# A change to a kernel

A Trainium2 kernel in raw Bass. Each change is traced through the code before it is run; then its result is given, and at the end why.

## The inputs

From the reference program:

~~~python
kernel_name = 'mk_decoder_preln_d1_seqx_r8_2d7449'
~~~

The reference program's inputs, by name, type and shape:

~~~text
x: float32 [2, 256, 512]
ctx_4096: float32 [2, 512, 512]
L0_attn_norm_w: float32 [512]
L0_attn_in_proj_w: float32 [18560, 512]
L0_attn_conv_w: float32 [10240, 4]
L0_attn_conv_b: float32 [10240]
L0_attn_dt_bias: float32 [128]
L0_attn_A_log: float32 [128]
L0_attn_Dp: float32 [128]
L0_attn_gnorm_w: float32 [8192]
L0_attn_out_proj_w: float32 [512, 8192]
L0_xattn_x1_scale: float32 [1]
L0_xattn_x1_zp: float32 [1]
L0_xattn_x2_scale: float32 [1]
L0_xattn_x2_zp: float32 [1]
L0_ffn_W_up: float32 [512, 512]
L0_ffn_gate_w: float32 [4, 512]
L0_ffn_expert_bias: float32 [4]
L0_ffn_lora_A: float32 [4, 8, 512]
L0_ffn_lora_B: float32 [4, 512, 8]
~~~

## The kernel

This version passes the check below. Parts that the changes do not touch are left out, as marked.

~~~python
from contextlib import ExitStack
import numpy as np
import concourse.bass as bass
from concourse import mybir
P = 128
D_MODEL = 512
KT = D_MODEL // P
TOK = 512
BLK = TOK // P
SEQS, SEQ = 2, 256
GROUPS = 8
PAIRS = 8
HEADS = 16
HD = 64
TILES = 2 * PAIRS + 2
CONVS = PAIRS + 2
WRING = 3
LEAD = 2
RING = 4
HALF = PAIRS // 2
TAPS = 4
PAD_TILES = 4
ROW = 32
EPS = 1e-5
MASKED = -1e30
EXPERTS, RANK = 4, 8
LORA = EXPERTS * RANK
ROUND = float(2 ** 23)
MID = 128.0
# ... lines 30 to 32 left out
ACT = mybir.ActivationFunctionType
ALU = mybir.AluOpType
AX_X = mybir.AxisListType.X
CREDIT = 2
O_CREDIT = 2 * BLK
A_CREDIT = BLK
def decoder_program(nc, x, w_in, conv_tab, d_tab, gn_tab, nw_tab, dtb_tab, alog_tab, w_out, ctx_in,
# ... lines 40 to 43 left out
    with ExitStack() as stack:
        def sem(name):
            return stack.enter_context(nc.semaphore(name))
# ... lines 47 to 49 left out
        def put(name, shape, dt, at=None):
            size = int(np.prod(shape[1:])) * (2 if dt == BF16 else 4)
            where = top[0] if at is None else at[0]
            t = nc.alloc_sbuf_tensor_at(name, shape, dt, offset=where)
            place[name] = where
            if at is None:
                top[0] = where + (size + 31) // 32 * 32
            else:
                at[0] = where + (size + 31) // 32 * 32
            return t
# ... lines 60 to 184 left out
        ps_p = [stack.enter_context(nc.psum_tensor(f"ps_p{i}", [P, TOK], F32)) for i in range(2)]
        ps_a = stack.enter_context(nc.psum_tensor("ps_a", [P, 2, TOK], F32))
        ps_t = stack.enter_context(nc.psum_tensor("ps_t", [P, TOK], F32))
        ps_y = stack.enter_context(nc.psum_tensor("ps_y", [P, TOK], F32))
        ps_o = stack.enter_context(nc.psum_tensor("ps_o", [P, TOK], F32))
        ps_x = stack.enter_context(nc.psum_tensor("ps_x", [P, TOK], F32))
# ... lines 191 to 283 left out
        def past(eng, s, count):
            if isinstance(count, int) and count < 1:
                return
            eng.wait_ge(s, count)
        def following(g, u, by):
            return (g + (u + by) // PAIRS, (u + by) % PAIRS)
        def exists(last, u, by):
            return not last or u + by < PAIRS
        def run_steps(eng, step):
            for u in range(HALF):
                step(0, u, False, True)
            with eng.Fori(0, GROUPS - 1) as g:
                for u in range(HALF, PAIRS):
                    step(g, u, False, False)
                for u in range(HALF):
                    step(g + 1, u, False, False)
            for u in range(HALF, PAIRS):
                step(GROUPS - 1, u, True, False)
        def hid_tile(u):
            return 2 + 2 * u
        def gate_tile(u):
            return 3 + 2 * u
        def conv_of(t):
            return t if t < 2 else 1 + t // 2
        def free_slot(g, u):
            return O_CREDIT + 2 * BLK * g - (BLK if u < HALF else 0)
        def turn_bank(k):
            return ps_t if k % 2 == 0 else ps_y
        def turn_bank_bf(k):
            return turn_bank(k)[:, 0:TOK // 2].bitcast(BF16)
        def bank_of(p, t):
            if isinstance(p, int) and p == 0 and t in (2, 3):
                return (ps_o, ps_x)[t - 2]
            return ps_p[t % 2]
# ... lines 318 to 321 left out
        def _(sp):
            def load_w(p, t):
                past(sp, w_lo_made, TILES * p + t - WRING + 1)
                sp.dma_start(w_raw[:, t % WRING, :],
                             w_in[bass.ds(TILES * p + t, 1)].rearrange("o p d -> p (o d)")
                             ).then_inc(w_in_s[t % WRING], 16)
            def load_wo(g, u):
                past(sp, wo_lo_made, CREDIT + PAIRS * g + u - 1)
                sp.dma_start(wo_raw[:, u % 2, :],
                             w_out[bass.ds(PAIRS * g + u, 1)].rearrange("o p d -> p (o d)")
                             ).then_inc(wo_in_s[u % 2], 16)
            def load_rows(g, u):
                past(sp, acs_spread, PAIRS * g + u - 1)
                for h in range(2):
                    sp.dma_start(rows[ROW * h:ROW * h + 2, u % 2, :].bitcast(F32),
                                 acs_rows[:, bass.ds(PAIRS * g + u, 1), h].rearrange("s o t -> s (o t)")
                                 ).then_inc(rows_in[u % 2], 16)
# ... lines 339 to 359 left out
            for t in range(2 + 2 * LEAD + WRING, 2 + 2 * LEAD + 5):
                load_w(0, t)
            def step(g, u, last, first):
                if exists(last, u, 2):
                    load_rows(*following(g, u, 2))
                if exists(last, u, LEAD):
                    load_w(*weights_ahead(g, u, 0))
                if exists(last, u, 2):
                    load_wo(*following(g, u, 2))
                if exists(last, u, LEAD):
                    load_w(*weights_ahead(g, u, 1))
                    if u == 5 and not last or u == 6:
                        load_w(*weights_ahead(g, u, 2))
            def weights_ahead(g, u, i):
                p, v = following(g, u, LEAD)
                t = hid_tile(v) + i - (1 if u == 6 else 0)
                return p, t + 5
# ... lines 377 to 391 left out
            sp.wait_ge(stored, 16 * BLK)
        @block.gpsimd
        def _(pool):
            nc.gpsimd.memset(half_f[:], -0.5).then_inc(pool_pre, 1)
            for ap in (ident, ident_bf):
                nc.gpsimd.memset(ap[:], 0.0).then_inc(pool_pre, 1)
            nc.gpsimd.memset(causal[:], 1.0).then_inc(pool_pre, 1)
            nc.gpsimd.memset(ones_f[:], 1.0).then_inc(pool_pre, 1)
            nc.gpsimd.memset(one_row[:], 1.0).then_inc(pool_pre, 1)
            pool.wait_ge(pool_pre, 6)
            for ap in (ident, ident_bf):
                nc.gpsimd.affine_select(out=ap[:], in_=ap[:], compare_op=ALU.not_equal, fill=1.0, base=0,
                                        pattern=[[-1, P]], channel_multiplier=1).then_inc(pool_pre, 1)
            nc.gpsimd.affine_select(out=causal[:], in_=causal[:], compare_op=ALU.is_ge, fill=0.0, base=0,
                                    pattern=[[1, P]], channel_multiplier=-1).then_inc(pool_pre, 1)
            pool.sem_inc(cdec_made, CREDIT)
            pool.sem_inc(y_lo_made, CREDIT)
            pool.wait_ge(vec_pre, V_VAR)
            nc.gpsimd.tensor_tensor(rstd_t[:], var_e[:], half_f[:], ALU.pow).then_inc(pool_pre, 1)
            pool.wait_ge(vec_pre, V_MS)
            nc.gpsimd.tensor_tensor(rms[:], ms_e[:], half_f[:], ALU.pow).then_inc(pool_pre, 1)
            for b in range(BLK):
                if b < 2:
                    pool.wait_ge(act_pre, A_HS + b)
                else:
                    pool.wait_ge(vec_pre, V_HS + b - 2)
                nc.gpsimd.tensor_tensor(acc[:, b, :], acc[:, b, :], xt[:, b, :], ALU.add
                                        ).then_inc(pool_pre, 1)
            def c_decayed(g, u):
                if u == 0:
                    pool.wait_ge(c_copied, g + 1)
                pool.wait_ge(e_made, PAIRS * g + u + 1)
                pool.wait_ge(y_made, CREDIT + PAIRS * g + u - 1)
                for h in range(2):
                    ins = nc.gpsimd.tensor_tensor(c_dec[:, u % 2, h], eacs[:, u % 2, h], c_cur[:], ALU.mult)
                ins.then_inc(cdec_made, 1)
            def low_part(g, u):
                pool.wait_ge(y_hi_made, PAIRS * g + u + 1)
                pool.wait_ge(o_made, free_slot(g, u))
                nc.gpsimd.tensor_tensor(y_lo[:, u, :], yg[:, u % 2, :], y_hi[:, u, :].bitcast(F32),
                                        ALU.subtract).then_inc(y_lo_made, 1)
            def norm(g):
                pool.wait_ge(ss_kept, g + 1)
                pool.wait_ge(o_added, A_CREDIT + 2 * BLK * g)
                nc.gpsimd.tensor_tensor(rstd_g[:], ss_g[:], half_f[:], ALU.pow).then_inc(rstd_made, 1)
            c_decayed(0, 0)
            def step(g, u, last, first):
                if exists(last, u, 1):
                    c_decayed(*following(g, u, 1))
                low_part(g, u)
                if u == 0 and not first:
                    norm(g - 1)
            run_steps(pool, step)
            norm(last_group)
            def inverse_deviation(i):
                b = slice(2 * (i % SEQS), 2 * (i % SEQS) + 2)
                pool.wait_ge(var_set, i + 1)
                nc.gpsimd.tensor_tensor(rstd_t[:, b], var_e[:, b], half_f[:, 0:2],
                                        ALU.pow).then_inc(rstd_set, 1)
            for i in range(SEQS):
                inverse_deviation(i)
            for i, (raw, hi, lo) in enumerate(((wz, wz_hi, wz_lo), (wup, wup_hi, wup_lo))):
                pool.wait_ge(f_hi_made, i + 1)
                nc.gpsimd.tensor_tensor(lo[:], raw[:], hi[:].bitcast(F32), ALU.subtract
                                        ).then_inc(f_lo_made, 1)
            for i in range(SEQS, 2 * SEQS):
                inverse_deviation(i)
        @block.scalar
        def _(act):
            act.sem_inc(ysq_made, CREDIT)
            act.sem_inc(prev_made, CREDIT)
            act.wait_ge(wdt_in, 16)
            nc.scalar.activation(wdt_hi[:], wdt_raw[:], ACT.Copy).then_inc(act_pre, 1)
            def hi_part(p, t):
                act.wait_ge(w_in_s[t % WRING], 96 * p + 16 * (t // WRING + 1))
                past(act, proj_made, TILES * p + t - WRING + 1)
                nc.scalar.activation(w_hi[:, t % WRING, :], w_raw[:, t % WRING, :],
                                     ACT.Copy).then_inc(w_hi_made, 1)
            act.wait_ge(pool_pre, G_CONST + 2)
            for b in range(2):
                act.wait_ge(vec_pre, V_ACC + b)
                nc.scalar.activation(hs[:, b, :], acc[:, b, :], ACT.Copy, scale=rms[:, b:b + 1]
                                     ).then_inc(act_pre, 1)
            hi_part(0, 0)
            act.wait_ge(tabs_in, 16 * 7)
            for k in range(KT):
                act.wait_ge(pe_pre, k + 1)
                nc.scalar.activation(h_hi[:, k, :], h_banks[k][:], ACT.Copy,
                                     scale=nw[:, k:k + 1]).then_inc(act_pre, 1)
            hi_part(0, 1)
            hi_part(0, 2)
            nc.scalar.activation(neg_a[:], alog[:], ACT.Exp).then_inc(act_pre, 1)
            act.wait_ge(pe_pre, PE_DT)
            nc.scalar.activation(dt_abs[:], ps_x[:], ACT.Abs, bias=dtb[:, 0:1]).then_inc(act_pre, 1)
            act.wait_ge(act_pre, A_ABS)
            nc.scalar.activation(ex[:], dt_abs[:], ACT.Exp, scale=-1.0).then_inc(act_pre, 1)
            def tap(p, t):
                i = conv_of(t)
                act.wait_ge(proj_made, TILES * p + t + 1)
                past(act, silu_made, CONVS * p + i - 1)
                nc.scalar.activation(cacc[:, i % 2].rearrange("c b t -> c (b t)"), bank_of(p, t)[:],
                                     ACT.Identity, bias=conv_g[:, i, TAPS:TAPS + 1],
                                     scale=conv_g[:, i, TAPS - 1:TAPS]).then_inc(tapped, 1)
            def tanh_conv(p, t):
                i = conv_of(t)
                act.wait_ge(conved, 3 * (CONVS * p + i) + 3)
                nc.scalar.activation(th[:, i % 2, :], cacc[:, i % 2].rearrange("c b t -> c (b t)"),
                                     ACT.Tanh).then_inc(conv_tanh, 1)
            def tanh_gate(p, u):
                act.wait_ge(proj_made, TILES * p + gate_tile(u) + 1)
                past(act, gate_made, PAIRS * p + u)
                nc.scalar.activation(thg[:], bank_of(p, gate_tile(u))[:], ACT.Tanh, scale=0.5).then_inc(gate_tanh, 1)
            def exp_rows(g, u):
                act.wait_ge(acs_spread, PAIRS * g + u + 1)
                act.wait_ge(cdec_made, CREDIT + PAIRS * g + u - 1)
                nc.scalar.activation(
                    eacs[:, u % 2], ps_a[:].rearrange("n h (b c i) -> n h b c i", b=SEQS, c=2)[:, :, :, 1, :],
                    ACT.Exp).then_inc(e_made, 1)
            def fall(g, u):
                if u == 0:
                    act.wait_ge(head_tabs, g + 1)
                act.wait_ge(acs_spread, PAIRS * g + u + 1)
                act.wait_ge(y_made, CREDIT + PAIRS * g + u - 1)
                for h in range(2):
                    for b in range(BLK):
                        ins = nc.scalar.activation(
                            decay[:, u % 2, h, b * P:(b + 1) * P], ps_a[:, h, b * P:(b + 1) * P], ACT.Relu,
                            scale=-1.0, bias=acs_g[:, b, 2 * u + h:2 * u + h + 1])
                ins.then_inc(fall_made, 1)
            def exp_decay(g, u):
                act.wait_ge(fall_made, PAIRS * g + u + 1)
                nc.scalar.activation(decay[:, u % 2], decay[:, u % 2], ACT.Exp, scale=-1.0
                                     ).then_inc(l_made, 1)
            def keep_state(g, u):
                act.wait_ge(state_made, CREDIT + PAIRS * g + u + 1)
                act.wait_ge(y_made, CREDIT + PAIRS * g + u - 1)
                nc.scalar.copy(prev[:, u % 2], ps_x[:, 0:2 * P].rearrange("n (b c) -> n b c", b=SEQS)
                               ).then_inc(prev_made, 1)
            def high_and_square(g, u):
                act.wait_ge(yg_made, PAIRS * g + u + 1)
                act.wait_ge(o_made, free_slot(g, u))
                nc.scalar.activation(y_hi[:, u, :], yg[:, u % 2, :], ACT.Copy).then_inc(y_hi_made, 1)
                act.wait_ge(ysum_made, CREDIT + PAIRS * g + u - 1)
                nc.scalar.activation(ysq[:, u % 2, :], yg[:, u % 2, :], ACT.Square).then_inc(ysq_made, 1)
            def hi_part_out(g, u):
                if u == 0:
                    act.wait_ge(out_tab_set, g + 1)
                act.wait_ge(wo_in_s[u % 2], 64 * g + 16 * (u // 2 + 1))
                act.wait_ge(o_made, free_slot(g, u))
                nc.scalar.activation(wo_hi[:, u, :], wo_raw[:, u % 2, :], ACT.Copy,
                                     scale=gn_g[:, u:u + 1]).then_inc(wo_hi_made, 1)
            def keep_bc(g):
                act.wait_ge(b_turned, g + 1)
                past(act, state_made, CREDIT + PAIRS * g)
                nc.scalar.copy(b_tok[:], ps_o[:, 0:2 * P].rearrange("n (b c) -> n b c", b=SEQS)
                               ).then_inc(btok_made, 1)
                act.wait_ge(silu_made, CONVS * g + 2)
                act.wait_ge(cdec_made, CREDIT + PAIRS * g)
                nc.scalar.copy(c_cur[:], c_t[:].rearrange("n (b c i) -> n b c i", b=SEQS, c=2)[:, :, 1, :]
                               ).then_inc(c_copied, 1)
            def keep_half(g, b):
                act.wait_ge(o_made, O_CREDIT + 2 * BLK * g + b + 1)
                nc.scalar.copy(o_part[:, b, :], ps_o[:]).then_inc(o_kept, 1)
            def context_scaled(q):
                act.wait_ge(scales_set, 1)
                act.wait_ge(ctx_in[q], 16)
                nc.scalar.activation(ctx_raw[:, q], ctx_raw[:, q], ACT.Relu, scale=inv[:, 1:2],
                                     bias=cst[:, 3:4]).then_inc(ctx_scaled, 1)
            def context_levels(q):
                act.wait_ge(ctx_rounded, q + 1)
                nc.scalar.activation(lvl2[:, q], ctx_raw[:, q], ACT.Identity, bias=unround[:, 0:1]
                                     ).then_inc(lvl2_made, 1)
            act.wait_ge(conv_tab_set, 1)
            for t in (0, 1):
                hi_part(0, t + WRING)
                tap(0, t)
            hi_part(0, 5)
            tanh_gate(0, 0)
            act.wait_ge(vec_pre, V_ACS)
            for b in range(SEQS):
                nc.scalar.activation(dtd_h[:, b, :], acs_h[:, 2 * b * P:(2 * b + 1) * P], ACT.Exp,
                                     scale=-1.0, bias=acs_h[:, (2 * b + 1) * P - 1:(2 * b + 1) * P]
                                     ).then_inc(act_pre, 1)
            act.wait_ge(pe_pre, PE_ACS_T)
            nc.scalar.activation(acs_all[:].rearrange("t b h -> t (b h)"), ps_y[:], ACT.Copy
                                 ).then_inc(act_pre, 1)
            act.wait_ge(pe_pre, PE_DT_T)
            nc.scalar.activation(dt_all[:].rearrange("t b h -> t (b h)"), ps_t[:], ACT.Copy
                                 ).then_inc(act_pre, 1)
            tanh_conv(0, 0)
            tanh_conv(0, 1)
            tap(0, 2)
            exp_rows(0, 0)
            hi_part(0, 6)
            tanh_conv(0, 2)
            fall(0, 0)
            keep_bc(0)
            exp_decay(0, 0)
            tap(0, 4)
            hi_part(0, 7)
            tanh_conv(0, 4)
            keep_state(0, 0)
            tanh_gate(0, 1)
            def step(g, u, last, first):
                near = exists(last, u, 1)
                ahead = exists(last, u, LEAD)
                p, v = following(g, u, LEAD)
                nxt = following(g, u, 1)
                if near:
                    exp_rows(*nxt)
                    fall(*nxt)
                if u == 7 and near:
                    keep_bc(nxt[0])
                if ahead:
                    hi_part(p, hid_tile(v) + 2 if u != 6 else 3)
                if u == 6 and not last:
                    tanh_conv(g + 1, 0)
                if near:
                    exp_decay(*nxt)
                hi_part_out(g, u)
                if last and u == 7:
                    context_scaled(0)
                high_and_square(g, u)
                if u == 6 and ahead:
                    tap(p, 1)
                    hi_part(p, 4)
                if ahead:
                    tap(p, hid_tile(v))
                if u == 6 and ahead:
                    tanh_conv(p, 1)
                    keep_state(*nxt)
                if ahead:
                    hi_part(p, hid_tile(v) + 3)
                    tanh_conv(p, hid_tile(v))
                if u >= HALF:
                    keep_half(g, u - HALF)
                if near and not (u == 6 and ahead):
                    keep_state(*nxt)
                if ahead:
                    tanh_gate(p, v)
                if u == 5 and not last:
                    hi_part(g + 1, 2)
                    act.wait_ge(conv_tab_set, g + 2)
                    tap(g + 1, 0)
            run_steps(act, step)
            context_levels(0)
            context_scaled(1)
            context_levels(1)
            def affine_stream(q):
                act.wait_ge(affine_set, q + 1)
                for b in (2 * q, 2 * q + 1):
                    nc.scalar.activation(n_t[:, b, :], acc[:, b, :], ACT.Identity, scale=aff[:, 0, b:b + 1],
                                         bias=aff[:, 1, b:b + 1]).then_inc(affine_made, 1)
            affine_stream(0)
            act.wait_ge(ffn_in, 80)
            act.wait_ge(o_made, O_CREDIT + 2 * BLK * GROUPS)
            for raw, hi in ((wz, wz_hi), (wup, wup_hi)):
                nc.scalar.activation(hi[:].rearrange("d k o -> d (k o)"), raw[:].rearrange("d k o -> d (k o)"),
                                     ACT.Copy).then_inc(f_hi_made, 1)
            affine_stream(1)
            nc.scalar.activation(lb_s[:], lb[:], ACT.Copy).then_inc(f_hi_made, 1)
            for i in range(2 * SEQS):
                q, j = divmod(i, 2)
                act.wait_ge(lvl1_turned, i + 1)
                nc.scalar.copy(lvl1_t[:, 2 * j:2 * j + 2, 2 * q * P:2 * (q + 1) * P],
                               turn_banks[j][:, 0:TOK // 2].bitcast(BF16).rearrange("d (k t) -> d k t", k=2)
                               ).then_inc(lvl1_kept, 1)
            for q in range(SEQS):
                act.wait_ge(shift_set, q + 1)
                for b in (2 * q, 2 * q + 1):
                    nc.scalar.activation(n_t[:, b, :], acc[:, b, :], ACT.Identity, scale=rstd_t[:, b:b + 1],
                                         bias=mshift[:, b:b + 1]).then_inc(n_made, 1)
                for j in range(2):
                    act.wait_ge(n_turned, 2 * q + j + 1)
                    nc.scalar.activation(n_hi[:, 2 * j:2 * j + 2, 2 * q * P:2 * (q + 1) * P],
                                         turn_banks[2 * q + j][:].rearrange("d (k t) -> d k t", k=2),
                                         ACT.Copy).then_inc(n_hi_made, 1)
            act.wait_ge(z_made, SEQS)
            nc.scalar.copy(z_t[:], ps_t[0:LORA + EXPERTS, :]).then_inc(zt_kept, 1)
        @block.tensor
        def _(pe):
            pe.sem_inc(y_made, CREDIT)
            pe.sem_inc(state_made, CREDIT)
            pe.sem_inc(o_made, O_CREDIT)
            pe.sem_inc(ss_summed, 1)
            def three(bank, stat_hi, stat_lo, mov_hi, mov_lo, first, last):
                nc.tensor.matmul(bank, stat_hi, mov_hi, start=first, stop=False)
                nc.tensor.matmul(bank, stat_lo, mov_hi, start=False, stop=False)
                return nc.tensor.matmul(bank, stat_hi, mov_lo, start=False, stop=last)
            pe.wait_ge(pool_pre, G_CONST)
            for k in range(KT):
                for b in range(BLK):
                    if k == 0:
                        if b < 2:
                            pe.wait_ge(act_pre, A_HS + b)
                        else:
                            pe.wait_ge(vec_pre, V_HS + b - 2)
                    ins = nc.tensor.transpose(h_banks[k][:, b * P:(b + 1) * P],
                                              hs[:, b, k * P:(k + 1) * P], ident[:])
                ins.then_inc(pe_pre, 1)
            pe.wait_ge(vec_pre, V_WDT)
            for k in range(KT):
                pe.wait_ge(vec_pre, V_HLO + k)
                ins = three(ps_x[:], wdt_hi[:, k * P:(k + 1) * P], wdt_lo[:, k * P:(k + 1) * P],
                            h_hi[:, k, :], h_lo[:, k, :], k == 0, k == KT - 1)
            ins.then_inc(pe_pre, 1)
            def project(p, t):
                pe.wait_ge(w_lo_made, TILES * p + t + 1)
                if isinstance(p, int) and p == 0 and t < 6:
                    if t == 3:
                        pe.wait_ge(vec_pre, V_DTX)
                    elif t > 3:
                        pe.wait_ge(conved, 3 * (t - 3))
                elif t == 0:
                    past(pe, conved, 3 * CONVS * p)
                elif t == 1:
                    past(pe, gate_made, PAIRS * p)
                elif t == 2:
                    past(pe, conved, 3 * (CONVS * p + 1))
                elif t == 3:
                    past(pe, conved, 3 * (CONVS * p + 2))
                elif t % 2 == 0:
                    pe.wait_ge(conved, 3 * (CONVS * p + conv_of(t)))
                else:
                    pe.wait_ge(gate_made, PAIRS * p + t // 2 - 1)
                s = t % WRING
                for k in range(KT):
                    w = slice(k * P, (k + 1) * P)
                    ins = three(bank_of(p, t)[:], w_hi[:, s, w], w_lo[:, s, w], h_hi[:, k, :], h_lo[:, k, :],
                                k == 0, k == KT - 1)
                ins.then_inc(proj_made, 1)
            def turn_hid(g, u):
                past(pe, hcd_made, PAIRS * g + u)
                pe.wait_ge(silu_made, CONVS * g + 2 + u + 1)
                for b in range(BLK):
                    ins = nc.tensor.transpose(ps_t[:, b * P:(b + 1) * P],
                                              hid[:, u % RING, b * P:(b + 1) * P], ident[:])
                ins.then_inc(hid_turned, 1)
            def spread(g, u):
                pe.wait_ge(rows_in[u % 2], 32 * HALF * g + 32 * (u // 2 + 1))
                past(pe, fall_made, PAIRS * g + u)
                for h in range(2):
                    r = slice(ROW * h, ROW * h + 2)
                    ins = nc.tensor.matmul(ps_a[:, h, :], ones_r[r, :], rows[r, u % 2, :], start=True, stop=True)
                ins.then_inc(acs_spread, 1)
            def states(g, u):
                pe.wait_ge(hcd_made, PAIRS * g + u + 1)
                if u == 0:
                    pe.wait_ge(cb_kept, g + 1)
                    pe.wait_ge(btok_made, g + 1)
                else:
                    pe.wait_ge(prev_made, CREDIT + PAIRS * g + u)
                if u == 1:
                    past(pe, ss_kept, g)
                for b in range(SEQS):
                    ins = nc.tensor.matmul(ps_x[:, b * P:(b + 1) * P], b_tok[:, b, :],
                                           hcd[:, u % 2, b, :], start=True, stop=True)
                ins.then_inc(state_made, 1)
            def scan(g, u):
                pe.wait_ge(m_made, PAIRS * g + u + 1)
                pe.wait_ge(hc_made, PAIRS * g + u + 1)
                pe.wait_ge(prev_made, CREDIT + PAIRS * g + u + 1)
                pe.wait_ge(cdec_made, CREDIT + PAIRS * g + u + 1)
                past(pe, y1_made, PAIRS * g + u)
                r = u % 2
                for b in range(BLK):
                    for h in range(2):
                        ch = slice(h * HD, (h + 1) * HD)
                        dst = ps_y[ch, b * P:(b + 1) * P]
                        ins = nc.tensor.matmul(dst, hc[:, r, b, ch], decay[:, r, h, b * P:(b + 1) * P],
                                               start=True, stop=(b % 2 == 0))
                    if b % 2 == 1:
                        for h in range(2):
                            ch = slice(h * HD, (h + 1) * HD)
                            dst = ps_y[ch, b * P:(b + 1) * P]
                            ins = nc.tensor.matmul(dst, prev[:, r, b // 2, ch], c_dec[:, r, h, b // 2, :],
                                                   start=False, stop=True)
                ins.then_inc(y_made, 1)
            def group_products(g):
                pe.wait_ge(silu_made, CONVS * g + 2)
                past(pe, o_kept, BLK * g - 1)
                for b in range(SEQS):
                    ins = nc.tensor.transpose(ps_o[:, b * P:(b + 1) * P],
                                              b_t[:, 2 * b * P:(2 * b + 1) * P], ident[:])
                ins.then_inc(b_turned, 1)
                past(pe, prev_made, CREDIT + PAIRS * g)
                for b in range(BLK):
                    ins = nc.tensor.matmul(ps_x[:, b * P:(b + 1) * P], b_t[:, b * P:(b + 1) * P],
                                           c_t[:, b * P:(b + 1) * P], start=True, stop=True)
                ins.then_inc(cb_made, 1)
            def sum_squares(g):
                pe.wait_ge(ysum_made, CREDIT + PAIRS * g + PAIRS)
                if not (isinstance(g, int) and g == last_group):
                    pe.wait_ge(prev_made, CREDIT + PAIRS * g + PAIRS + 1)
                for b in range(BLK):
                    ins = nc.tensor.matmul(ps_x[:, b:b + 1], ysum[:, b * P:(b + 1) * P], ones_f[:, 0:1],
                                           start=True, stop=True)
                ins.then_inc(ss_summed, 1)
            def out_half(g, half, b):
                if b == 0:
                    pe.wait_ge(y_lo_made, CREDIT + PAIRS * g + HALF * (half + 1))
                    pe.wait_ge(wo_lo_made, CREDIT + PAIRS * g + HALF * (half + 1))
                if half == 0 and b == 0:
                    pe.wait_ge(o_added, A_CREDIT + 2 * BLK * g)
                elif half == 0 or b == 0:
                    pe.wait_ge(o_kept, BLK * g + (b if half == 0 else BLK))
                else:
                    pe.wait_ge(o_added, A_CREDIT + 2 * BLK * g + 2 * b - 1)
                t = slice(b * P, (b + 1) * P)
                for u in range(HALF * half, HALF * (half + 1)):
                    ins = three(ps_o[:], y_hi[:, u, t], y_lo[:, u, t], wo_hi[:, u, :], wo_lo[:, u, :],
                                u % HALF == 0, u % HALF == HALF - 1)
                ins.then_inc(o_made, 1)
            def last_half(b, pairs):
                t = slice(b * P, (b + 1) * P)
                for u in pairs:
                    ins = three(tail_banks[b][:], y_hi[:, u, t], y_lo[:, u, t], wo_hi[:, u, :],
                                wo_lo[:, u, :], u == HALF, u == PAIRS - 1)
                return ins
            for t in range(4):
                project(0, t)
            pe.wait_ge(vec_pre, V_ACS)
            for b in range(BLK):
                ins = nc.tensor.transpose(ps_y[:, b * P:(b + 1) * P], acs_h[:, b * P:(b + 1) * P], ident[:])
            ins.then_inc(pe_pre, 1)
            for b in range(BLK):
                ins = nc.tensor.transpose(ps_t[:, b * P:(b + 1) * P], dt_h[:, b * P:(b + 1) * P], ident[:])
            ins.then_inc(pe_pre, 1)
            project(0, 4)
            spread(0, 0)
            pe.wait_ge(vec_pre, V_DTD)
            pe.wait_ge(gate_made, 1)
            for b in range(SEQS):
                ins = nc.tensor.transpose(ps_x[:, b * P:(b + 1) * P], dtd_h[:, b, :], ident[:])
            ins.then_inc(pe_pre, 1)
            pe.wait_ge(vec_pre, V_TOK)
            pe.wait_ge(act_pre, A_DT)
# ... lines 829 to 831 left out
            states(0, 0)
            def step(g, u, last, first):
                near = exists(last, u, 1)
                ahead = exists(last, u, LEAD)
                p, v = following(g, u, LEAD)
                nxt = following(g, u, 1)
                if near:
                    spread(*nxt)
                scan(g, u)
                if u == 0 and not first:
                    sum_squares(g - 1)
                if u == 7 and near:
                    group_products(nxt[0])
                if near:
                    turn_hid(*nxt)
                if u == 6 and ahead:
                    project(p, 1)
                if ahead:
                    project(p, hid_tile(v))
                if u == 7 and near:
                    pe.wait_ge(btok_made, g + 2)
                if u >= HALF:
                    out_half(g, 0, u - HALF)
                elif not first:
                    out_half(g - 1, 1, u)
                if near:
                    states(*nxt)
                if ahead:
                    project(p, gate_tile(v))
                if u == 5 and not last:
                    project(g + 1, 0)
            run_steps(pe, step)
            for b in range(BLK):
# ... lines 865 to 870 left out
                for u in range(HALF, PAIRS):
                    if b == 0 and u == HALF + 1:
                        sum_squares(last_group)
                    if b == 0 and u == PAIRS - 1:
                        pe.wait_ge(y_lo_made, CREDIT + PAIRS * GROUPS)
                        pe.wait_ge(wo_lo_made, CREDIT + PAIRS * GROUPS)
# ... lines 877 to 879 left out
            def column_sum(q):
                pe.wait_ge(lvl2_made, q + 1)
                for k in range(KT):
                    ins = nc.tensor.matmul(sum_banks[q][:], ones_bf[:], lvl2[:, q, k, :], start=(k == 0),
                                           stop=(k == KT - 1))
                ins.then_inc(col_summed, 1)
# ... lines 886 to 916 left out
            def forward(b, tiles=range(KT)):
                t = slice(b * P, (b + 1) * P)
                for k in tiles:
                    three(tail_banks[b][:], n_hi[:, k, t], n_lo[:, k, t], wup_hi[:, k, :], wup_lo[:, k, :],
                          k == 0, False)
            def add_lora(b):
                nc.tensor.matmul(tail_banks[b][:], zm_t[:, b, :], lb_s[:], start=False,
                                 stop=True).then_inc(f_made, 1)
            def turn_stream(q):
                for j in range(2):
                    if q == 0 and j == 0:
                        pe.wait_ge(rows_kept, 1)
                    elif q == 1:
# ... lines 930 to 938 left out
            def small_products(q):
                pe.wait_ge(n_lo_made, 2 * (q + 1))
                t = slice(2 * q * P, 2 * (q + 1) * P)
                for k in range(KT):
                    ins = three(ps_t[0:nz, t], wz_hi[:, k, :], wz_lo[:, k, :], n_hi[:, k, t], n_lo[:, k, t],
                                k == 0, k == KT - 1)
                ins.then_inc(z_made, 1)
# ... lines 946 to 971 left out
        def _(dve):
            pre = [0]
            def mark(ins):
                ins.then_inc(vec_pre, 1)
                pre[0] += 1
                return pre[0]
# ... lines 978 to 1012 left out
            def conv_table(p):
                past(dve, conved, 3 * CONVS * p)
                nc.vector.tensor_copy(conv_g[:], conv_all[:, bass.ds(p, 1)].rearrange(
                    "c o u k -> c (o u) k")).then_inc(conv_tab_set, 1)
                dve.wait_ge(conv_tab_set, p + 1)
            conv_table(0)
            def lo_part(p, t):
                dve.wait_ge(w_hi_made, TILES * p + t + 1)
                s = t % WRING
                nc.vector.tensor_tensor(w_lo[:, s, :], w_raw[:, s, :], w_hi[:, s, :].bitcast(F32),
                                        ALU.subtract).then_inc(w_lo_made, 1)
# ... lines 1024 to 1033 left out
            def conv(p, t):
                i = conv_of(t)
                c = CONVS * p + i
                dve.wait_ge(tapped, c + 1)
                src = bank_of(p, t)[:].rearrange("c (b t) -> c b t", b=SEQS)
                for j in range(1, TAPS):
                    if j > 1:
                        dve.wait_ge(conved, 3 * c + j - 1)
                    dst = cacc[:, i % 2, :, j:SEQ]
                    nc.vector.scalar_tensor_tensor(
                        out=dst, in0=src[:, :, 0:SEQ - j], scalar=conv_g[:, i, TAPS - 1 - j:TAPS - j],
                        in1=dst, op0=ALU.mult, op1=ALU.add).then_inc(conved, 1)
            def silu(p, t):
                i = conv_of(t)
                dve.wait_ge(conv_tanh, CONVS * p + i + 1)
                dst = hid[:, (i - 2) % RING, :] if i >= 2 else (b_t, c_t)[i][:]
                if i == 1:
                    past(dve, c_copied, p)
                nc.vector.scalar_tensor_tensor(
                    out=dst, in0=th[:, i % 2, :], scalar=1.0, in1=cacc[:, i % 2].rearrange("c b t -> c (b t)"),
                    op0=ALU.add, op1=ALU.mult).then_inc(silu_made, 1)
            def silu_gate(p, u):
                dve.wait_ge(gate_tanh, PAIRS * p + u + 1)
                nc.vector.scalar_tensor_tensor(out=gate[:, u % RING, :], in0=thg[:], scalar=1.0,
                                               in1=bank_of(p, gate_tile(u))[:], op0=ALU.add,
                                               op1=ALU.mult).then_inc(gate_made, 1)
# ... lines 1060 to 1073 left out
            def mix(g, u):
                dve.wait_ge(l_made, PAIRS * g + u + 1)
                if u == 0:
                    dve.wait_ge(cb_kept, g + 1)
                m = decay[:, u % 2]
                nc.vector.tensor_tensor(m, m, cb[:].rearrange("j b i -> j (b i)").unsqueeze(1).to_broadcast(
                    [P, 2, TOK]), ALU.mult).then_inc(m_made, 1)
            def gated(g, u):
                dve.wait_ge(y_made, CREDIT + PAIRS * g + u + 1)
                nc.vector.scalar_tensor_tensor(out=y1[:], in0=hid[:, u % RING, :], scalar=d_g[:, u:u + 1],
                                               in1=ps_y[:], op0=ALU.mult, op1=ALU.add).then_inc(y1_made, 1)
                dve.wait_ge(y1_made, PAIRS * g + u + 1)
                dve.wait_ge(ysq_made, CREDIT + PAIRS * g + u - 1)
                dve.wait_ge(y_lo_made, CREDIT + PAIRS * g + u - 1)
                nc.vector.tensor_tensor(yg[:, u % 2, :], y1[:], gate[:, u % RING, :],
                                        ALU.mult).then_inc(yg_made, 1)
            def add_squares(g, u):
                if u == 0:
                    return
                dve.wait_ge(ysq_made, CREDIT + PAIRS * g + u + 1)
                if u == 1:
                    dve.wait_ge(ss_summed, g + 1)
                    nc.vector.tensor_tensor(ysum[:], ysq[:, 0, :], ysq[:, 1, :], ALU.add
                                            ).then_inc(ysum_made, 2)
                else:
                    dve.wait_ge(ysum_made, CREDIT + PAIRS * g + u)
                    nc.vector.tensor_tensor(ysum[:], ysum[:], ysq[:, u % 2, :], ALU.add
                                            ).then_inc(ysum_made, 1)
            def lo_part_out(g, u):
                dve.wait_ge(wo_hi_made, PAIRS * g + u + 1)
                nc.vector.scalar_tensor_tensor(
                    out=wo_lo[:, u, :], in0=wo_raw[:, u % 2, :], scalar=gn_g[:, u:u + 1],
                    in1=wo_hi[:, u, :].bitcast(F32), op0=ALU.mult, op1=ALU.subtract
                ).then_inc(wo_lo_made, 1)
            def keep_squares(g):
                dve.wait_ge(ss_summed, g + 2)
                nc.vector.tensor_scalar(ss_g[:], ps_x[:, 0:BLK], 1.0 / (PAIRS * P), 4 * EPS, ALU.mult,
                                        ALU.add).then_inc(ss_kept, 1)
            def add_out(g, b):
                if b == 0:
                    dve.wait_ge(rstd_made, g + 1)
                dve.wait_ge(o_made, O_CREDIT + 2 * BLK * g + BLK + b + 1)
                nc.vector.tensor_tensor(o_part[:, b, :], ps_o[:], o_part[:, b, :], ALU.add
                                        ).then_inc(o_added, 1)
                dve.wait_ge(o_added, A_CREDIT + 2 * BLK * g + 2 * b + 1)
                nc.vector.scalar_tensor_tensor(
                    out=acc[:, b, :], in0=o_part[:, b, :], scalar=rstd_g[:, b:b + 1],
                    in1=acc[:, b, :], op0=ALU.mult, op1=ALU.add).then_inc(o_added, 1)
            def keep_cb(g):
                dve.wait_ge(cb_made, g + 1)
                nc.vector.tensor_tensor(cb[:], ps_x[:].rearrange("j (b i) -> j b i", b=BLK),
                                        causal[:].unsqueeze(1).to_broadcast([P, BLK, P]), ALU.mult
                                        ).then_inc(cb_kept, 1)
            def head_tables(g):
                h = bass.ds(HEADS * g, HEADS)
                nc.vector.tensor_copy(acs_g[:], acs_all[:, :, h])
                nc.vector.tensor_copy(dt_g[:], dt_all[:, :, h])
                nc.vector.tensor_copy(dtd_g[:], dtd_all[:, :, h]).then_inc(head_tabs, 1)
                dve.wait_ge(head_tabs, g + 1)
            def out_tables(g):
                past(dve, y1_made, PAIRS * g)
                dve.wait_ge(wo_lo_made, CREDIT + PAIRS * g)
                nc.vector.tensor_copy(d_g[:], d_all[:, bass.ds(g, 1)].rearrange("c o u -> c (o u)"))
                nc.vector.tensor_copy(gn_g[:], gn_all[:, bass.ds(g, 1)].rearrange("c o u -> c (o u)")
                                      ).then_inc(out_tab_set, 1)
                dve.wait_ge(out_tab_set, g + 1)
# ... lines 1140 to 1202 left out
            dve.wait_ge(pool_pre, G_RES)
            def step(g, u, last, first):
                near = exists(last, u, 1)
                ahead = exists(last, u, LEAD)
                p, v = following(g, u, LEAD)
                nxt = following(g, u, 1)
                if exists(last, u, LEAD - 1):
                    if u == 7:
                        silu(nxt[0], 1)
                        head_tables(nxt[0])
                    silu(nxt[0], hid_tile(nxt[1]))
                    silu_gate(*nxt)
                if u == 6 and not last:
                    lo_part(g + 1, 2)
                    conv(g + 1, 0)
                if u == 0:
                    out_tables(g)
                gated(g, u)
                if u == 0 and not first:
                    keep_squares(g - 1)
                if u == 7 and near:
                    keep_cb(nxt[0])
                if near:
                    tokens_hid(*nxt)
                if u == 6 and not last:
                    silu(g + 1, 0)
                if near:
                    mix(*nxt)
                if u == 6 and ahead:
                    conv(p, 1)
                    lo_part(p, 3)
                    lo_part(p, 4)
                elif ahead:
                    lo_part(p, hid_tile(v) + 2)
                lo_part_out(g, u)
                if ahead:
                    conv(p, hid_tile(v))
                add_squares(g, u)
                if ahead:
                    lo_part(p, hid_tile(v) + 3)
                if u < HALF and not first:
                    add_out(g - 1, u)
                if u == 5 and not last:
                    conv_table(g + 1)
                if last and u == 6:
                    scales()
            done = [0]
            def note(ins):
                ins.then_inc(vec_chain, 1)
                done[0] += 1
            def chain():
                dve.wait_ge(vec_chain, done[0])
            def context_rounded(q):
                dve.wait_ge(ctx_scaled, q + 1)
                v = ctx_raw[:, q]
                nc.vector.tensor_scalar(v, v, 255.0, ROUND, ALU.min, ALU.add).then_inc(ctx_rounded, 1)
# ... lines 1259 to 1278 left out
            def shift_mean(s):
                b = slice(2 * s, 2 * s + 2)
                dve.wait_ge(rstd_set, SEQS + s + 1)
                nc.vector.scalar_tensor_tensor(out=mshift[:, b], in0=mv[:, b, 0], scalar=-1.0,
                                               in1=rstd_t[:, b], op0=ALU.mult, op1=ALU.mult
                                               ).then_inc(shift_set, 1)
# ... lines 1285 to 1287 left out
            def variances(q):
                pair = (2 * q, 2 * q + 1)
                for b in pair[1:]:
                    note(nc.vector.bn_stats(stats[:, b, :], acc[:, b, :]))
                chain()
                for b in pair:
                    note(nc.vector.bn_aggr(mv[:, b, :], stats[:, b, :]))
                chain()
                nc.vector.tensor_scalar_add(var_e[:, 2 * q:2 * q + 2], mv[:, 2 * q:2 * q + 2, 1], EPS
                                            ).then_inc(var_set, 1)
            def affine(q):
                b = slice(2 * q, 2 * q + 2)
                dve.wait_ge(rstd_set, q + 1)
                note(nc.vector.tensor_scalar(aff[:, 0, b], rstd_t[:, b], inv[:, 0:1], None, ALU.mult))
                chain()
                note(nc.vector.scalar_tensor_tensor(out=aff[:, 1, b], in0=mv[:, b, 0], scalar=-1.0,
                                                    in1=aff[:, 0, b], op0=ALU.mult, op1=ALU.mult))
                chain()
                nc.vector.tensor_scalar(aff[:, 1, b], aff[:, 1, b], cst[:, 1:2], None, ALU.add
                                        ).then_inc(affine_set, 1)
# ... lines 1308 to 1327 left out
            def levels(q):
                pair = (2 * q, 2 * q + 1)
                for b in pair:
                    dve.wait_ge(affine_made, b + 1)
                    note(nc.vector.tensor_scalar(n_t[:, b, :], n_t[:, b, :], 0.0, 255.0, ALU.max, ALU.min))
                chain()
                for b in pair:
                    nc.vector.tensor_scalar(lvl1[:, b, :], n_t[:, b, :], ROUND, -(ROUND + MID), ALU.add,
                                            ALU.add).then_inc(lvl1_made, 1)
# ... lines 1337 to 1339 left out
            def column_sums(q):
                dve.wait_ge(col_summed, q + 1)
                nc.vector.tensor_scalar(col[:, q, :], sum_banks[q][:], s12[:, 1:2], s12[:, 3:4],
                                        ALU.mult, ALU.add).then_inc(col_kept, 1)
                dve.wait_ge(col_kept, q + 1)
            def add_sums(b):
                note(nc.vector.scalar_tensor_tensor(out=acc[:, b, :], in0=col[:, b // 2, :],
                                                    scalar=rsum[:, b:b + 1], in1=acc[:, b, :],
                                                    op0=ALU.add, op1=ALU.add))
                chain()
            def add_product(b):
                dve.wait_ge(x_made, b + 1)
                note(nc.vector.scalar_tensor_tensor(out=acc[:, b, :], in0=tail_banks[b][:],
                                                    scalar=s12[:, 0:1], in1=acc[:, b, :],
                                                    op0=ALU.mult, op1=ALU.add))
                chain()
                if b % 2 == 0:
                    note(nc.vector.bn_stats(stats[:, b, :], acc[:, b, :]))
            def low_part_stream(q):
                for j in range(2):
                    dve.wait_ge(n_hi_made, 2 * q + j + 1)
                    part = n_hi[:, 2 * j:2 * j + 2, 2 * q * P:2 * (q + 1) * P]
                    nc.vector.tensor_tensor(n_lo[:, 2 * j:2 * j + 2, 2 * q * P:2 * (q + 1) * P],
                                            turn_banks[2 * q + j][:].rearrange("d (k t) -> d k t", k=2),
                                            part.bitcast(F32), ALU.subtract).then_inc(n_lo_made, 1)
# ... lines 1365 to 1426 left out
G_CONST = 9
G_RES = G_CONST + 2 + BLK
A_WDT = 1
A_HS = A_WDT + 1
A_HHI = A_HS + 2
A_NEG = A_HHI + KT
A_ABS = A_NEG + 1
A_EX = A_ABS + 1
A_DTD = A_EX + SEQS
A_ACS = A_DTD + 1
A_DT = A_ACS + 1
V_VAR = 2 * BLK + 1
V_MS = V_VAR + 3
V_ACC = V_MS + 1
V_HS = V_ACC + BLK
V_WDT = V_HS + 2
V_HLO = V_WDT + 3
V_DTX = V_HLO + KT + 1
V_ACS = V_DTX + 5 + 5 + 3 + BLK
V_ACS_SPLIT = V_ACS + 2
V_DTD = V_ACS_SPLIT + 1
V_TOK = V_DTD + 1
PE_DT = KT + 1
PE_ACS_T = PE_DT + 1
PE_DT_T = PE_ACS_T + 1
PE_DTD_T = PE_DT_T + 1
def kernel(**inputs):
# ... lines 1454 to 1492 left out
    for name, value in arrays.items():
        value = np.ascontiguousarray(value)
        feeds["in_" + name] = value
        args.append(nc.dram_tensor("in_" + name, value.shape, F32, kind="ExternalInput").ap())
    acs_rows = nc.dram_tensor("acs_rows", (2, GROUPS * PAIRS, 2, TOK), F32, kind="Internal").ap()
    out = nc.dram_tensor("out", a["x"].shape, F32, kind="ExternalOutput").ap()
# ... lines 1499 to 1502 left out
~~~

## The check

Each version is built for the chip and then run in the instruction-level simulator with its race detector on. The run must end, and the outputs must be finite and agree with the reference within bounds. A version can fail by a data race, a semaphore race, a deadlock, NaN or inf, wrong values, a read of memory that it has not written, or a refusal by the build. The simulator fills memory that was never written with NaN and refuses most reads of bytes that still belong to an earlier tile. The race detector takes semaphore waits and drains, with what follows from them, as order. Queue order serves between TensorE's matmuls and transposes, except in the row-tile case below; on another engine it does not order a compute instruction's write after an earlier compute instruction's read, whatever the distance. It also counts as data races, when nothing orders them, two engines on one PSUM bank and 32-partition quadrant, reads included; two matmuls from different row tiles of one tiling mode into one bank and quadrant; and two Pool instructions in which different Q7 cores both read or both write the same 16 partitions, the cores being counted from each operand's start partition. A wait on an engine's compute instruction covers its earlier compute instructions. Most reads of SBUF or PSUM bytes last written under another tensor's name are refused, padding included.

## Change 1, to the kernel above

~~~diff
--- before.py
+++ after.py
@@ -589,8 +589,8 @@
             exp_decay(0, 0)
             tap(0, 4)
             hi_part(0, 7)
+            keep_state(0, 0)
             tanh_conv(0, 4)
-            keep_state(0, 0)
             tanh_gate(0, 1)
             def step(g, u, last, first):
                 near = exists(last, u, 1)
@@ -619,13 +619,14 @@
                     tap(p, hid_tile(v))
                 if u == 6 and ahead:
                     tanh_conv(p, 1)
+                if first or u == 6 and ahead:
                     keep_state(*nxt)
                 if ahead:
                     hi_part(p, hid_tile(v) + 3)
                     tanh_conv(p, hid_tile(v))
                 if u >= HALF:
                     keep_half(g, u - HALF)
-                if near and not (u == 6 and ahead):
+                if near and not (first or u == 6):
                     keep_state(*nxt)
                 if ahead:
                     tanh_gate(p, v)
~~~

### Trace

1. Hunks.
 - Hunk 1 (ScalarE prologue): `keep_state(0, 0)` moves ahead of `tanh_conv(0, 4)`. It touches `ps_x`, `prev[:, 0]`, `th[:, 1]`, `cacc[:, 1]`, and waits on `state_made`, `y_made`, `conved`.
 - Hunk 2a (ScalarE `step`): the early `keep_state(*nxt)` is now guarded by `first or u == 6 and ahead`, outside the block that holds `tanh_conv(p, 1)`.
 - Hunk 2b: the late `keep_state(*nxt)` is guarded by `near and not (first or u == 6)`, formerly `near and not (u == 6 and ahead)`. It touches `prev`, `ps_x`, `prev_made`.

2. Hunk 1. `keep_state(0, 0)` waits `state_made >= 2 + 0 + 1 = 3` and `y_made >= 1`, the latter met by the credit of 2. The third `state_made` comes from `states(0, 0)`, which waits `hcd_made >= 1`, `cb_kept >= 1` and `btok_made >= 1`. `keep_bc(0)` precedes on ScalarE, so `btok_made` is already issued. Does `hcd_made` 1 need `tanh_conv(0, 4)`? `turn_hid(0, 0)` needs `silu_made >= 3`, that is convs of tiles 0, 1 and 2, whose tanh calls all stand earlier. The body of `tokens_hid` and the DVE prologue are left out, so whether DVE places `silu(0, 4)` first is not visible. Nothing printed forms a cycle here.

3. Does hunk 1 remove an ordering that some reader leaned on? `silu` of tile 4 waits `conv_tanh >= 4` directly. The next writer of `cacc[:, 1]`, `tap` with i = 5, waits `silu_made` 4, and that silu follows the tanh read. `prev[:, 0]` is read by `scan(0, 0)` behind `prev_made >= 3`. These waits name the instructions themselves.

4. Hunk 2a, first trips: `first` is True only for g = 0, u = 0..3, where `near` and `ahead` are both True. At u = 0, `keep_state(0, 1)` waits `state_made >= 4` and `y_made >= 2`. Can PE reach `states(0, 1)` without the now later `hi_part(0, 9)` and `tanh_conv(0, 6)`? PE's step 0 does spread(0,1), scan(0,0), turn_hid(0,1), `project(0, 6)`, then `states(0, 1)`. `project(0, 6)` waits `w_lo_made >= 7` (hi_part 6 was in the prologue) and `conved >= 3 * 4 = 12`, the conv of tile 4. `turn_hid(0, 1)` waits `silu_made >= 4`, whose tanh was in the prologue. `states` waits `hcd_made >= 2`; DVE's `tokens_hid(0, 1)` comes before its `conv(0, 6)`. None asks for the postponed ScalarE work. At u = 3, `keep_state(0, 4)` follows the same pattern: `project(0, 12)` needs hi_part 12, and step 3 issues hi_part(0, 14) before the early keep, with 12 older still.

5. Middle trips. In the loop, u = 4, 5, 7, 0..3 have `first` False: early guard False, late guard True, so one call each. At u = 6 with `last` False, `ahead` is True: early guard True, late guard False, one call, in its old place. No difference from before.

6. Last trips, g = 7, `last` True. u = 4: `near` True, late guard True, `keep_state(7, 5)`. u = 5: `keep_state(7, 6)`. u = 6: `near = exists(True, 6, 1)` is 7 < 8, True; `ahead = exists(True, 6, 2)` is 8 < 8, False; `first` False. The early guard is `False or (True and False)`, False. The late guard is `True and not (False or True)`, False. The old late guard gave `True and not (True and False)`, True. So `keep_state(7, 7)` is never issued. At u = 7 `near` is False, so nothing replaces it.

7. Who waits for it? Increments of `prev_made`: `act.sem_inc(prev_made, CREDIT)` gives 2, and `keep_state` runs for (0,0) through (7,6), 63 calls, total 65. PE's step (7, 7) runs `scan(7, 7)`, whose `pe.wait_ge(prev_made, CREDIT + PAIRS * g + u + 1)` is 2 + 56 + 7 + 1 = 66. No other printed line increments `prev_made`, and none of the printed engines calls `keep_state` elsewhere. PE stops at that wait for ever.

8. Is anything wrong reached before that? `states(7, 7)` on PE in step 6 waits `prev_made >= 2 + 56 + 7 = 65`, which is met by `keep_state(7, 6)`. It writes `ps_x` after that read. `scan(7, 7)` is the next consumer and is blocked, so `prev[:, 1]` is not read stale. DVE's `gated(7, 7)` then waits `y_made >= 66` with 65 available, and ScalarE's `high_and_square(7, 7)` waits `yg_made >= 64`; both stand still and `stored` is never completed.

9. Weighing: the early moves show no printed race or cycle. The dropped call at g = 7, u = 6 is certain on every schedule and leaves TensorE waiting for 66 with 65 increments. The forecast is a hang.

Verdict before the run: it deadlocks (chance of passing: 2 in 100).

### Result

The version deadlocked.

~~~text
DeadlockException: Deadlock detected!
simulate(): machine quiescent with 6 timeline(s) still parked — deadlock:
  The program has branches, so an instruction said to be still to come may never run.
  Core 0: PE is stuck at I-3145 (EventSemaphore, just before kernel.py:762): prev_made (Sem145) is 65 and must be >= 66. Everything found on this core that adds to it has run; ACT I-1690 (TensorCopy, kernel.py:528) is the last in program order.
  Core 0: DVE is stuck at I-4341 (TensorScalarPtr, kernel.py:1084): y_made (Sem146) is 65 and must be >= 66. PE I-3157 (Matmult, kernel.py:768) would add 1, but comes 12 instructions after I-3145, where PE is stuck.
  Core 0: ACT is stuck at I-1726 (EventSemaphore, just before kernel.py:533): yg_made (Sem148) is 63 and must be >= 64. DVE I-4345 (TensorTensor, kernel.py:1089) would add 1, but comes 2 instructions after I-4341, where DVE is stuck.
  Core 0: PL is stuck at I-792 (EventSemaphore, just before kernel.py:431): y_hi_made (Sem151) is 63 and must be >= 64. ACT I-1727 (Activation, kernel.py:533) would add 1, but comes 1 instruction after I-1726, where ACT is stuck.
  Core 0: SP is stuck at I-600 (DMACopy, kernel.py:388): y_made (Sem146) is 65 and must be >= 66. PE I-3157 (Matmult, kernel.py:768) would add 1, but comes 12 instructions after I-3145, where PE is stuck.
~~~

## Trying a fix

Steps 6 and 7 of the trace found this fault: PE is parked with `prev_made` at 65 against 66, because the late guard drops `keep_state(7, 7)` at g = 7, u = 6. The repair must let that trip through the late guard again, leaving the early calls alone.

~~~diff
--- before.py
+++ after.py
@@ -627,5 +627,5 @@
                 if u >= HALF:
                     keep_half(g, u - HALF)
-                if near and not (first or u == 6):
+                if near and not (first or u == 6 and ahead):
                     keep_state(*nxt)
                 if ahead:
~~~

The late guard becomes the exact complement of the early one under `near`, so every pair gets one `keep_state`, 64 calls in all, and `prev_made` reaches 66. At g = 7, u = 6 the call regains its old place. The early calls for u = 0 to 3 and in the prologue stay; the trace found no cycle there. What remains is a wait in left-out DVE lines that could hold `hcd_made` or the conv of tile 4 behind a later tanh. Chance of passing: 88 in 100.

The patched version passed the check.

The run confirms that the restored late guard ends the deadlock and that the early `keep_state` calls pass as well; the patched version was not run on a chip. The patch cures the fault, adds no wait and keeps all of the change except the faulty condition. The doubt in the forecast concerned left-out DVE lines, and the run met no deadlock there. Neither hunk was tested alone.

## Why change 1 failed

A wait for at least a count can pass only if the increments issued reach that count, so the two guarded places in `step` must together issue `keep_state(*nxt)` once on every trip where `near` holds. Before the change, the late guard negated the early guard's whole condition, `u == 6 and ahead`, which protected the last trips. A chip would hang as well: the Trainium skill's page on debugging hangs lists unsatisfiable semaphore waits as a cause (not run).

The trace in hindsight. The forecast was right. Step 6 decided it by evaluating both guards at g = 7, u = 6, and step 7 made the count; both hold. The follow-on waits that step 8 gives for DVE and ScalarE match the message too. The open doubt was whether the earlier `keep_state` calls in the prologue and in the `first` steps could form a cycle or a race. Step 2 left the DVE prologue order unseen, and step 4 relied on the place of `tokens_hid`, whose body is left out. The patched version keeps those moves and passes, so the check finds no fault in them; this says nothing about timing on a chip.

To carry over. When a call is split between two guarded places in an unrolled step, evaluate both guards on the last trips, where `near` and `ahead` differ, and compare the total of increments with the largest wait.
